# A change to a kernel

A Trainium2 kernel in raw Bass. Each change is traced through the code before it is run; then its result is given, and at the end why.

## The inputs

From the reference program:

~~~python
kernel_name = 'mk_recurrent_d1_jaxref_r4_da2846'
_drawn_inputs = setup_inputs
def setup_inputs(seed: int=0):
    np.random.seed(seed)
    _w = jnp.asarray
    def _L0_attn_setup():
        import jax, jax.numpy as jnp
        import numpy as np
        D_IN = 512
        D_OUT = 512
        NUM_HEADS = 16
        HEAD_DIM = D_OUT // NUM_HEADS
        BLOCK_SIZE = 512
        BATCH = 4
        key = jax.random.key(seed)
        k_x, k_q, k_k, k_v, k_o = jax.random.split(key, 5)
        scale = 1.0 / np.sqrt(D_IN)
        return {'x': jax.random.normal(k_x, (BATCH, BLOCK_SIZE, D_IN), dtype=jnp.float32), 'Wq': jax.random.normal(k_q, (D_OUT, D_IN), dtype=jnp.float32) * scale, 'Wk': jax.random.normal(k_k, (D_OUT, D_IN), dtype=jnp.float32) * scale, 'Wv': jax.random.normal(k_v, (D_OUT, D_IN), dtype=jnp.float32) * scale, 'Wo': jax.random.normal(k_o, (D_OUT, D_OUT), dtype=jnp.float32) * scale}
    _L0_attn_in = _L0_attn_setup()
    def _L0_ffn_setup():
        import jax, jax.numpy as jnp
        import numpy as np
        B, S, D, H = (4, 512, 512, 2048)
        def fwht(x):
            orig_shape = x.shape
            n = orig_shape[-1]
            x = x.reshape(-1, n)
            h = 1
            while h < n:
                xb = x.reshape(-1, n // (2 * h), 2, h)
                a = xb[:, :, 0, :]
                b = xb[:, :, 1, :]
                x = jnp.stack([a + b, a - b], axis=2).reshape(-1, n)
                h *= 2
            scale = jnp.asarray(1.0 / np.sqrt(n), dtype=x.dtype)
            return (x * scale).reshape(orig_shape)
        key = jax.random.key(seed)
        kx, k1, k2, k3 = jax.random.split(key, 4)
        x = jax.random.normal(kx, (B, S, D), dtype=jnp.float32)
        W1 = jax.random.normal(k1, (H, D), dtype=jnp.float32) * (1.0 / np.sqrt(D))
        W2 = jax.random.normal(k2, (D, H), dtype=jnp.float32) * (1.0 / np.sqrt(H))
        W3 = jax.random.normal(k3, (H, D), dtype=jnp.float32) * (1.0 / np.sqrt(D))
        return {'x': x, 'W1': W1, 'W2': W2, 'W3': W3}
    _L0_ffn_in = _L0_ffn_setup()
    _d = {'L0_attn_x': _L0_attn_in['x'], 'L0_attn_Wq': _L0_attn_in['Wq'], 'L0_attn_Wk': _L0_attn_in['Wk'], 'L0_attn_Wv': _L0_attn_in['Wv'], 'L0_attn_Wo': _L0_attn_in['Wo'], 'L0_ffn_W1': _L0_ffn_in['W1'], 'L0_ffn_W2': _L0_ffn_in['W2'], 'L0_ffn_W3': _L0_ffn_in['W3']}
    _x0 = _d['L0_attn_x']
    _d['L0_attn_x'] = jax.random.normal(jax.random.fold_in(jax.random.key(seed), 1), (2, 1024, 512), dtype=_x0.dtype)
    del _x0
    return _d
def setup_inputs(seed=0):
    import zlib
    import numpy as np
    out = dict(_drawn_inputs(seed))
    spreads = {}
    factors = {}
    for name, (base, spread) in spreads.items():
        noise = np.random.default_rng([zlib.crc32(name.encode()), seed]).standard_normal(out[name].shape)
        drawn = base * np.exp(spread * noise) if base else spread * noise
        out[name] = jnp.asarray(drawn.astype(out[name].dtype))
    for name, factor in factors.items():
        out[name] = (out[name] * factor).astype(out[name].dtype)
    return out
~~~

## The kernel

This version passes the check below. Parts that the changes do not touch are left out, as marked.

~~~python
import concourse.bass as bass
from concourse import mybir
from contextlib import ExitStack
import itertools
F32 = mybir.dt.float32
F32R = mybir.dt.float32r
F16 = mybir.dt.float16
BF16 = mybir.dt.bfloat16
ALU = mybir.AluOpType
ACT = mybir.ActivationFunctionType
AX = mybir.AxisListType
P = 128
B, S, D = 2, 1024, 512
HID = 2048
NH, DH = 16, 32
KT = D // P
JT = HID // P
NT = S // P
W = 512
NC = S // W
TPC = W // P
SCALE = float(DH) ** -0.5
# ... lines 23 to 33 left out
NS = len(STEPS)
MAX_ORDER = [7, 0, 5, 1, 6, 2, 4, 3]
NE = 4
SLOTS = NH * NS
# ... lines 38 to 42 left out
MT_AT = 7
NARROW_LAST = (3,)
V_TOP = 1024.0
# ... lines 46 to 52 stand in the diff
WV_AT = {9: (0, 1), 10: (2, 3)}
MAX_BEFORE = {1: [0], 2: [1, 2], 3: [3, 4], 4: [5, 6], 5: [7]}
MT_BEFORE = 7
NB = 4
GROUPS = 4
LAST_SLAB_AT = 4
GMM = 3 * KT
FFN_SHARE = [4, 5, 4, 3, 5, 3, 4, 4, 4, 3, 5, 4]
X_PARTS = [(0, 1), (1, 2), (2, 3), (3, 4), (4, 6), (6, 8)]
# ... lines 62 to 68 stand in the diff
NORM_AT = [(1, 0), (2, 0)]
FFN_ALL = NH * GROUPS * GMM
def ffn_upto(g):
    even, last = SLOTS - NS, SLOTS + 2
    if g < even:
        return FFN_PRE + (g + 1) // NS * GROUPS * GMM + sum(FFN_SHARE[:(g + 1) % NS])
    done = FFN_PRE + even * GROUPS * GMM // NS
    return min(FFN_ALL, done + (FFN_ALL - done) * (g + 1 - even) // (last + 1 - even))
def ffn_slot(i):
    return next(g for g in range(-1, SLOTS + DRAIN) if ffn_upto(g) > i)
def build(nc, x, wq, wk, wv, wo, w1w3, w2, hadamard, out):
# ... lines 80 to 83 left out
    with ctx:
        def sb(name, shape, dt, stack=ctx):
            return stack.enter_context(nc.sbuf_tensor(name, shape, dt))
        def bank(name, banks=1):
            return ctx.enter_context(nc.psum_tensor(name, [P, banks, W], F32))
        def sem(name):
            return ctx.enter_context(nc.semaphore(name))
        ident = sb("ident", [P, P], F32)
        had_r = sb("had_r", [P, P], F32R)
        v_scale = sb("v_scale", [P, D], F32)
        v_unscale = sb("v_unscale", [P, KT], F32)
        causal = sb("causal", [P, S], BF16)
        with ExitStack() as r:
            wv_raw = sb("wv_raw", [P, KT, D], F32, r)
            wht_mid = sb("wht_mid", [P, JT, P], F32, r)
        ctx_nat = sb("ctx_nat", [P, NT, D], F32)
        w13 = sb("w13", [P, 2, D], F32)
        stage = [sb(f"stage{i}", [P, D], F32) for i in range(3)]
        stats = sb("stats", [P, NT, 6], F32)
        mv = sb("mv", [P, NT, 2], F32)
        var, std, rstd, tmp = (sb(n, [P, NT], F32) for n in ("var", "std", "rstd", "tmp"))
        w13_ssq = sb("w13_ssq", [P, JT], F32)
        w13_pow, w13_scale, w13_half, w13_unscale = (
            sb(n, [P, JT], F32) for n in ("w13_pow", "w13_scale", "w13_half", "w13_unscale"))
        with ExitStack() as r:
            hidden = sb("hidden", [P, JT, S], F32, r)
        w_hi = [sb(f"w{m}_hi", [P, KT, D], F32R) for m in range(3)]
        w_lo = [sb(f"w{m}_lo", [P, KT, D], F32R) for m in range(3)]
# ... lines 112 to 118 left out
        with ExitStack() as r:
# ... lines 120 to 131 left out
            ones_r = sb("ones_r", [P, P], F32R, r)
            qk_lo3 = sb("qk_lo3", [P, W], F32R, r)
            sb("room_before_x", [P, 2 * D - 2 * NT - 3 * P - W], F32, r)
# ... lines 135 to 137 left out
            with ExitStack() as q:
                qk_hi = [sb(f"qk_hi{i}", [P, W], F32R, q) for i in range(NB)]
                qk_lo = [*(sb(f"qk_lo{i}", [P, W], F32R, q) for i in range(NB - 1)), qk_lo3]
                had = sb("had", [P, P], F32, q)
# ... lines 142 to 148 stand in the diff
        q_st = [t[:, 0, :] for t in qk_st]
        k_st = [t[:, 1, :] for t in qk_st]
        g_hi, g_lo = [sb("g_hi0", [P, JT // 2, D], F32R)], [sb("g_lo0", [P, JT // 2, D], F32R)]
        ct_hi = [sb(f"ct_hi{i}", [P, KT, P], F32R) for i in range(2)]
        ct_lo = [sb(f"ct_lo{i}", [P, KT, P], F32R) for i in range(2)]
        g_hi.append(sb("g_hi1", [P, JT // 2, D], F32R))
        g_lo.append(sb("g_lo1", [P, JT // 2, D], F32R))
# ... lines 156 to 161 left out
        M = bank("m", 2)
        X = bank("xs")
        O = bank("o")
        const_ready = sem("const_ready")
        had_in = sem("had_in")
        phase_done = sem("phase_done")
        x_loaded = [sem(f"x_loaded{i}") for i in range(len(X_PARTS))]
        weight_in = [sem(f"weight_in{i}") for i in range(5)]
        w2_in = [sem(f"w2_in{i}") for i in range(5)]
        split_hi, split_lo = sem("split_hi"), sem("split_lo")
        stats_done, mv_done, var_done, sqrt_done, newton = (
            sem(n) for n in ("stats_done", "mv_done", "var_done", "sqrt_done", "newton"))
        xn_done, xt_ps, xt_hi_done, xt_lo_done = (
            sem(n) for n in ("xn_done", "xt_ps", "xt_hi_done", "xt_lo_done"))
        proj_ps, proj_hi_done, proj_lo_done = (sem(n) for n in ("proj_ps", "proj_hi_done", "proj_lo_done"))
        wv_in, wv_abs, bound_ps, v_scale_step, unscale_ps, unscale_done = (
            sem(n) for n in ("wv_in", "wv_abs", "bound_ps", "v_scale_step", "unscale_ps", "unscale_done"))
        wv_scaled, wv_hi_done, wv_lo_done = sem("wv_scaled"), sem("wv_hi_done"), sem("wv_lo_done")
        wo_in, wo_hi_done, wo_lo_done = sem("wo_in"), sem("wo_hi_done"), sem("wo_lo_done")
        qk_stored = [sem(f"qk_stored{i}") for i in range(NB)]
        wht_loaded = [sem(f"wht_loaded{i}") for i in range(2)]
        wht_step, wht_stored = sem("wht_step"), sem("wht_stored")
        ones_ready, ssq_ready = sem("ones_ready"), sem("ssq_ready")
        stack_in = [sem(f"stack_in{i}") for i in range(3)]
        max_ps, max_done, mt_ps, m_hi_done, m_lo_done, m_in = (
            sem(n) for n in ("max_ps", "max_done", "mt_ps", "m_hi_done", "m_lo_done", "m_in"))
        scores_ps, exp_done, mask_done, p_hi_done, p_lo_done, pv_done = (
            sem(n) for n in ("scores_ps", "exp_done", "mask_done", "p_hi_done", "p_lo_done", "pv_done"))
        max_begun, mask_begun = sem("max_begun"), sem("mask_begun")
# ... lines 191 to 197 stand in the diff
        ct_ps, ct_hi_done, ct_lo_done, attn_ps, attn_done = (
            sem(n) for n in ("ct_ps", "ct_hi_done", "ct_lo_done", "attn_ps", "attn_done"))
        w2_hi, w2_lo = ([v[:].rearrange("p k c -> p (k c)")[:, i * D:(i + 1) * D] for i in range(2)]
                        for v in (h_hi[1], h_lo[1]))
        had_ready, w2_hi_done, w2_lo_done = sem("had_ready"), sem("w2_hi_done"), sem("w2_lo_done")
        had_ps, g_hi_done, g_lo_done, g_stored = (
            sem(n) for n in ("had_ps", "g_hi_done", "g_lo_done", "g_stored"))
        g_in = [sem(f"g_in{i}") for i in range(2)]
        h_hi_done = [sem(f"h_hi_done{i}") for i in range(2)]
        h_lo_done = [sem(f"h_lo_done{i}") for i in range(2)]
        h_used = [sem(f"h_used{i}") for i in range(2)]
        silu_t, silu_s = sem("silu_t"), sem("silu_s")
        silu_a = [sem(f"silu_a{i}") for i in range(2)]
        x_again = [sem(f"x_again{i}") for i in range(2)]
        y_done = [sem(f"y_done{i}") for i in range(2)]
        y_stored = [sem(f"y_stored{i}") for i in range(2)]
        block = ctx.enter_context(nc.Block())
        NQ = 2 * KT
        def split_no(b, i):
            return b * NQ + i
        raw = [*(t[:] for t in stage), w13[:, 0, :], w13[:, 1, :]]
        def weights_loaded(b, i):
            return (b * len(range(i % 5, NQ, 5)) + i // 5 + 1) * 16
        def begin_at_one(e, *counters):
            for s in counters:
                e.sem_inc(s, 1)
        def after(e, s, count):
            if count > 0:
                e.wait_ge(s, count)
# ... lines 227 to 230 left out
        QK_GROUPS = ([(c, m, o) for c in range(NC - 1) for m in range(2) for o in range(KT)]
                     + [(NC - 1, m, o) for o in range(KT) for m in range(2)])
        NQK = len(QK_GROUPS)
        NG = NQK + NT
        FIRST_HEAD_GROUP = NQK - 2 * KT + 1
        FIRST_STACK = FIRST_HEAD_GROUP + 2
        def group_bank(g):
            return (F[0], O if g < NQK else SB[0], X if g < NQK else O, F[1])[g % 4][:, 0, :]
# ... lines 239 to 245 stand in the diff
            need, end = max(c * W, k * P), (c + 1) * W
            return min(need, end - 2 * P), need, end
        def max_parts(t):
            half = (t + 1) * P // 2
            if t >= TPC:
                return M[:].rearrange("p b w -> p (b w)")[:, W - half:W + half], [(0, half), (half, 2 * half)]
            return X[:, 0, 0:(t + 1) * P], [(0, (t + 1) * P)]
# ... lines 253 to 279 left out
        for q in range(0, SLOTS, TPC):
            at = min(q // NS * NS + CTX_AT[q % NS // TPC], SLOTS + 2)
            CTX_PLAN.setdefault(at, []).append((q, q + TPC))
        MT_PLAN = {NS * (j - 1) + MT_AT: j for j in range(1, NH)}
# ... lines 284 to 290 left out
        def _(sp):
# ... lines 292 to 297 left out
            def load_first(b):
                xv = x[b].rearrange("(t p) d -> p t d", p=P)
                def load_part(i):
                    at = slice(*X_PARTS[i])
                    sp.dma_start(xb[:, at, :], xv[:, at, :]).then_inc(x_loaded[i], 16)
# ... lines 303 to 321 left out
            def project(b):
# ... lines 323 to 326 left out
                sp.dma_start(wv_raw[:], wv.rearrange("(k p) d -> p k d", p=P)).then_inc(wv_in, 16)
                if b == 0:
                    load_slab(1)
                for g, (c, m, o) in enumerate(QK_GROUPS):
                    sp.wait_ge(proj_lo_done, b * NG + g + 1)
                    for part, src in enumerate((qk_hi, qk_lo)):
                        sp.dma_start(qk_parts[2 * m + part, o * P:(o + 1) * P, c * W:(c + 1) * W].bitcast(F32),
                                     src[g % NB][:].bitcast(F32)).then_inc(qk_stored[g % NB], 16)
# ... lines 335 to 340 stand in the diff
                        for i in range(NB):
                            sp.wait_ge(qk_stored[i], (b * (NQK // NB) + (FIRST_HEAD_GROUP - i) // NB + 1) * QK_STORES)
# ... lines 343 to 346 left out
                        load_stack(sp, b * NH + 1)
                for i in range(NB):
# ... lines 349 to 354 stand in the diff
                if n % NH == 0:
                    sp.wait_ge(split_lo, split_no(n // NH, 5))
                sp.dma_start(w13[:], w1w3[n % NH]).then_inc(w13_in, 16)
# ... lines 358 to 362 left out
            def heads(b):
                n0 = b * NH
                for j in range(NH):
                    n = n0 + j
# ... lines 367 to 372 stand in the diff
                    if b == 0 and j == LAST_SLAB_AT - 1:
                        store_slab(2)
                        load_slab(3)
                    if b == 0 and j == LAST_SLAB_AT + 8:
                        store_slab(D // P - 1)
                sp.wait_ge(w13_lo_done, 4 * (n0 + NH))
                for half in range(2):
                    after(sp, wo_lo_done, b * KT + 2 * half if half else 0)
# ... lines 381 to 383 left out
                if b == 0:
                    sp.wait_ge(wht_stored, D // P * 16)
# ... lines 386 to 390 left out
            def load_w2b(a):
                sp.dma_start(raw[a % 5], w2b_dram[a]).then_inc(w2_in[a % 5], 16)
            def tail(b):
                if b == 0:
                    for a in range(0, JT, 2):
# ... lines 396 to 399 left out
                        half, at = divmod(a, JT // 2)
# ... lines 401 to 443 left out
        def _(pool):
# ... lines 445 to 452 left out
            def slab_step(s, st, half, part):
# ... lines 454 to 471 left out
                if n > 1:
                    at = (slice(None), slice(part * n // 2, (part + 1) * n // 2))
                    o, a, c = dv[at][:, :, half, :], sv[at][:, :, 0, :], sv[at][:, :, 1, :]
                else:
                    at = slice(part * h * P // 2, (part + 1) * h * P // 2)
# ... lines 477 to 483 left out
            def mask(q):
                pool.wait_ge(exp_done, q + 1)
# ... lines 486 to 488 left out
                                   channel_multiplier=-1).then_inc(mask_done, 1)
# ... lines 490 to 496 stand in the diff
                pool.tensor_tensor(w13_lo[n % 2][at], w13[at], w13_hi[n % 2][at], ALU.subtract
# ... lines 498 to 512 left out
            def heads(b):
                for j in range(NH):
                    n = b * NH + j
                    for s in range(TPC):
                        mask(n * NS + s)
                    if j > 0:
# ... lines 519 to 525 stand in the diff
                    mask(n * NS + 2 * TPC)
                    combine(n, 0)
# ... lines 528 to 535 left out
            for b in range(B):
# ... lines 537 to 539 left out
                if b == 0:
                    pool.memset(ones_r[:].bitcast(F32), 1.0).then_inc(ones_ready, 1)
                    pool.memset(w13_ssq[:], 0.0).then_inc(ssq_ready, 1)
# ... lines 543 to 552 left out
        def _(act):
            def split_weight(b, i):
                act.wait_ge(weight_in[i % 5], weights_loaded(b, i))
                act.activation(w_hi[i // KT][:, i % KT, :], raw[i % 5], ACT.Copy).then_inc(split_hi, 1)
# ... lines 557 to 563 left out
            def xt(b, t):
# ... lines 565 to 567 left out
                act.activation(xt_hi[:, :, t * P:(t + 1) * P], xt_bank(t).rearrange("p (k c) -> p k c", k=KT),
                               ACT.Copy).then_inc(xt_hi_done, 1)
            def x16(b, t):
                act.wait_ge(xt_lo_done, b * NT + t + 1)
                act.activation(x16_hi[:, :, t * P:(t + 1) * P], xt_bank(t).rearrange("p (k c) -> p k c", k=KT),
                               ACT.Copy, scale=X_TOP).then_inc(x16_hi_done, 1)
            def project(b):
                def qk(g):
                    act.wait_ge(proj_ps, b * NG + g + 1)
                    if b > 0 or g >= NB:
                        act.wait_ge(qk_stored[g % NB], (b * NQK + g) // NB * QK_STORES)
                    act.activation(qk_hi[g % NB][:], group_bank(g), ACT.Copy,
                                   scale=SCALE if QK_GROUPS[g][1] == 0 else 1.0).then_inc(proj_hi_done, 1)
# ... lines 581 to 587 left out
                for g in range(NQK):
# ... lines 589 to 594 left out
                    for t in XT_AFTER.get(g, ()):
                        xt(b, t)
                    if g - 1 in WV_AT:
                        for kt in WV_AT[g - 1]:
# ... lines 599 to 607 stand in the diff
                for t in range(NT):
                    g = NQK + t
# ... lines 610 to 617 stand in the diff
                act.wait_ge(scores_ps, q + 1)
                after(act, p_lo_done, q - NE + 1)
                act.activation(expd[q % NE][:, 0:end - need], SB[q % 2][:, 0, need - start:end - start],
                               ACT.Exp).then_inc(exp_done, 1)
            def probs_hi(q):
                n, s = divmod(q, NS)
                _, need, end = score_cols(*STEPS[s])
                act.wait_ge(exp_done, q + 1)
# ... lines 626 to 630 left out
            def copy_o(n, c):
                act.wait_ge(pv_done, n * NS + (NS if c else TPC))
                after(act, ctx_done, (n - 1) * NC + c + 1)
                act.activation(o_sb[c][:], O[:, 0, 0:TPC * VN].rearrange("p (t v) -> p t v", v=VN), ACT.Copy
                               ).then_inc(o_copied, 1)
            def tanh(n, c):
                act.wait_ge(ffn_ps, n * GROUPS + 2 * c + 1)
                if n == 3 * KT and c == 0:
# ... lines 639 to 661 stand in the diff
                n0 = b * NH
                act.preload_act_table(ACT.Exp)
                act.wait_ge(split_lo, split_no(b, NQ))
                for i in range(NB):
                    act.wait_ge(qk_stored[i], (b + 1) * (NQK // NB) * QK_STORES)
                for g in range(SLOTS + DRAIN):
# ... lines 668 to 674 left out
                    if 1 <= g <= SLOTS:
                        probs_hi(n0 * NS + g - 1)
# ... lines 677 to 684 stand in the diff
                        maxima_hi(n0 + MT_PLAN[g - 1])
                    if 0 <= g - SLOTS - CT_AT - 1 < 2:
                        ct_high(b, g - SLOTS - CT_AT - 1)
            def ct_high(b, t):
# ... lines 689 to 691 left out
                act.activation(ct_hi[t % 2][:], ct_bank(t).rearrange("p (k c) -> p k c", k=KT),
                               ACT.Copy).then_inc(ct_hi_done, 1)
            def tail(b):
                def hidden_hi(t, halves=(0, 1)):
                    for i in halves:
                        act.wait_ge(h_used[i], 1 + t + b * NT)
                        act.activation(h_hi[i][:], hidden[:, i * (JT // 2):(i + 1) * (JT // 2), bass.ds(t * P, P)],
                                       ACT.Copy).then_inc(h_hi_done[i], 1)
                def w2_high(a):
# ... lines 701 to 703 left out
                    act.activation(w2_hi[a % 2], raw[a % 5], ACT.Copy).then_inc(w2_hi_done, 1)
                def attn_copy(t):
                    act.wait_ge(attn_ps, b * NT + t + 1)
                    act.activation(ctx_nat[:, t, :], M[:, t % 2, :], ACT.Copy).then_inc(attn_done, 1)
# ... lines 708 to 754 left out
        def _(dve):
# ... lines 756 to 794 left out
            def normalise(b, half):
                tiles, c = range(half * TPC, (half + 1) * TPC), slice(half * TPC, (half + 1) * TPC)
# ... lines 797 to 814 left out
            def xt(b, t):
                dve.wait_ge(xt_hi_done, b * NT + t + 1)
                at = (slice(None), slice(None), slice(t * P, (t + 1) * P))
                dve.tensor_tensor(xt_lo[at], xt_bank(t).rearrange("p (k c) -> p k c", k=KT),
                                  xt_hi[at].bitcast(F32), ALU.subtract).then_inc(xt_lo_done, 1)
            def x16(b, t):
                dve.wait_ge(x16_hi_done, x16_no(b, t))
                at = (slice(None), slice(None), slice(t * P, (t + 1) * P))
# ... lines 823 to 829 stand in the diff
                                  ALU.logical_shift_right, ALU.bitwise_and).then_inc(w13_scale_step, 1)
                dve.wait_ge(w13_scale_step, 5 * n + 1)
                dve.tensor_scalar(scale, power, 0x7F800000, 0, ALU.bitwise_xor, ALU.bitwise_or
                                  ).then_inc(w13_scale_step, 1)
                dve.tensor_scalar(w13_half[at], w13_pow[at], 2.0 ** 49 / X_TOP, None, ALU.mult
                                  ).then_inc(w13_scale_step, 1)
                dve.scalar_tensor_tensor(w13_unscale[at], w13_pow[at], 2.0 ** 100 / X_TOP ** 2, w13_pow[at], ALU.mult,
                                         ALU.mult).then_inc(w13_scale_step, 1)
                dve.wait_ge(w13_scale_step, 5 * n + 2)
                dve.tensor_scalar(w13_scale[at], w13_scale[at], 2.0 ** -51, 2.0 ** 76, ALU.mult, ALU.min
                                  ).then_inc(w13_scale_step, 1)
            def project(b):
                def qk(g):
                    dve.wait_ge(proj_hi_done, b * NG + g + 1)
                    ps, hi = group_bank(g), qk_hi[g % NB][:].bitcast(F32)
                    dve.scalar_tensor_tensor(qk_lo[g % NB][:], ps, SCALE if QK_GROUPS[g][1] == 0 else 1.0, hi,
                                             ALU.mult, ALU.subtract).then_inc(proj_lo_done, 1)
# ... lines 847 to 854 left out
                for g in range(NQK):
# ... lines 856 to 860 left out
                        normalise(b, 1)
                    for t in XT_AFTER.get(g, ()):
# ... lines 863 to 870 stand in the diff
                                wv_absolute(kt)
                        if g == BOUND_AFTER:
                            scale_of_v(0)
                            scale_of_v(1)
                        if g == NQK - 1:
# ... lines 876 to 882 left out
                for t in range(NT):
                    heads_of = lambda v: v.rearrange("p (h d) -> p h d", h=NH)
                    for r in MAX_BEFORE.get(t, []):
                        maxima(b * NH, r)
                    g = NQK + t
# ... lines 888 to 893 stand in the diff
                    if t == MT_BEFORE - 1:
                        maxima_lo(b * NH)
                for r in range(FIRST_MAX_AT.count(None)):
                    maxima(b * NH + 1, r)
            def maxima(n, r):
                t = MAX_ORDER[r]
# ... lines 900 to 903 left out
                dve.tensor_tensor_reduce(out=bank, in0=bank,
                                         in1=causal[:, S - width:S], scale=1.0, scalar=LOWEST, op0=ALU.add,
                                         op1=ALU.max, accum_out=mx[n % 2][:, t:t + 1]).then_inc(max_done, 1)
# ... lines 907 to 932 left out
                                         ).then_inc(gate_done, 1)
# ... lines 934 to 940 stand in the diff
                n0 = b * NH
                for g in range(SLOTS + DRAIN):
                    j, s = divmod(g, NS)
                    for jm, r in MAX_PLAN.get(g - 1, []):
# ... lines 945 to 951 left out
                    for jf, c, m in GROUP_PLAN.get(g - 1, []):
                        if m == 0:
# ... lines 954 to 965 stand in the diff
                dve.wait_ge(ct_hi_done, b * NT + t + 1)
# ... lines 967 to 1035 left out
        def _(pe):
# ... lines 1037 to 1052 left out
            def project(b):
# ... lines 1054 to 1075 left out
                def group(g):
                    if g >= 4:
                        pe.wait_ge(proj_lo_done, b * NG + g - 3)
# ... lines 1079 to 1081 left out
                    if g < NQK:
                        c, m, r = QK_GROUPS[g]
                        pe.wait_ge(xt_lo_done, b * NT + (c + 1) * TPC)
                        pe.wait_ge(split_lo, split_no(b, (m + 1) * KT))
                    else:
                        t, m = g - NQK, 2
                        pe.wait_ge(wv_lo_done, (b + 1) * KT)
# ... lines 1089 to 1103 left out
                for g in range(2, NG):
                    if g - NQK in MAX_BEFORE:
                        pe.wait_ge(proj_lo_done, b * NG + NQK)
                        pe.wait_ge(unscale_done, 1)
                        for r in MAX_BEFORE[g - NQK]:
                            maxima(b * NH, r)
                    if g - NQK == MT_BEFORE:
                        transpose_maxima(b * NH)
                    group(g)
                    for t in XT_AFTER.get(g, ()):
                        transpose_xn(b, t)
                    if b == 0 and g == BOUND_AFTER:
# ... lines 1116 to 1122 stand in the diff
                pe.wait_ge(proj_lo_done, (b + 1) * NG - 3)
                ffn(b * NH, 0, FFN_PRE)
            def bound_of_v():
# ... lines 1126 to 1128 left out
                for kt in range(KT):
                    pe.wait_ge(wv_abs, kt + 1)
                    pe.matmul(M[:, 0, :], ones_r[:], w_lo[2][:, kt, :], start=kt == 0, stop=kt == KT - 1
                              ).then_inc(bound_ps, 1)
            def transpose_v_scale():
                pe.wait_ge(v_scale_step, 2)
                pe.wait_ge(x16_lo_done, x16_no(0, 7))
                for kt in range(KT):
# ... lines 1137 to 1145 stand in the diff
                if r == 0:
                    pe.wait_ge(stack_in[n % NH % 3], stacks_loaded(n))
                if r == 1:
# ... lines 1149 to 1156 stand in the diff
                                   start=True, stop=True)
                mm.then_inc(max_ps, 1)
            def transpose_maxima(n):
                pe.wait_ge(max_done, (n + 1) * NT)
                pe.transpose(X[0:NT, 0, 0:P], mx[n % 2][:], ident[:]).then_inc(mt_ps, 1)
# ... lines 1162 to 1170 left out
            def context(q):
# ... lines 1172 to 1174 left out
                if s == 0 and n % NH == 0:
                    pe.wait_ge(proj_lo_done, (n // NH + 1) * NG)
# ... lines 1177 to 1180 left out
                for t in range(need // P, end // P):
                    at = t * P - need
# ... lines 1183 to 1188 left out
            def ffn(n, first, end):
                for i in range(first, end):
# ... lines 1191 to 1195 left out
                    if g == 1 and k == 0 and n % NH == 0:
                        pe.wait_ge(proj_lo_done, (n // NH + 1) * NG)
# ... lines 1198 to 1202 left out
                    if k == GMM - 1:
                        mm.then_inc(ffn_ps, 1)
            def heads(b):
                n0 = b * NH
                pe.wait_ge(ones_ready, 4 * (b + 1) + 1)
                pe.wait_ge(proj_lo_done, (b + 1) * NG - 2)
                def some_ffn(at, upto):
                    while at < upto:
                        j, i = divmod(at, GROUPS * GMM)
                        end = min(GROUPS * GMM, i + upto - at)
                        ffn(n0 + j, i, end)
                        at += end - i
                for g in range(SLOTS + DRAIN):
                    last = g % NS in NARROW_LAST
                    if g < SLOTS and not last:
                        scores(n0 * NS + g)
# ... lines 1219 to 1226 stand in the diff
                        scores(n0 * NS + g)
                    for first, end in CTX_PLAN.get(g, []):
                        for q in range(first, end):
# ... lines 1230 to 1235 stand in the diff
                        pe.wait_ge(max_done, (n0 + NH) * NT)
                        pe.wait_ge(m_lo_done, n0 + NH)
                        for t in range(2):
                            transpose_ctx(b, t)
            def transpose_ctx(b, t):
                if t == 2:
                    pe.wait_ge(exp_done, (b + 1) * NH * NS)
# ... lines 1243 to 1307 left out
def kernel(L0_attn_x, L0_attn_Wq, L0_attn_Wk, L0_attn_Wv, L0_attn_Wo, L0_ffn_W1, L0_ffn_W2, L0_ffn_W3):
# ... lines 1309 to 1311 left out
    def tiles(w):
# ... lines 1313 to 1323 left out
        "w1w3": np.ascontiguousarray(np.stack([tiles(L0_ffn_W1), tiles(L0_ffn_W3)], axis=2)),
# ... lines 1325 to 1334 left out
~~~

## The check

Each version is built for the chip and then run in the instruction-level simulator with its race detector on. The run must end, and the outputs must be finite and agree with the reference within bounds. A version can fail by a data race, a semaphore race, a deadlock, NaN or inf, wrong values, a read of memory that it has not written, or a refusal by the build. The simulator fills memory that was never written with NaN and refuses most reads of bytes that still belong to an earlier tile. The race detector takes semaphore waits and drains, with what follows from them, as order. Queue order serves between TensorE's matmuls and transposes, except in the row-tile case below; on another engine it does not order a compute instruction's write after an earlier compute instruction's read, whatever the distance. It also counts as data races, when nothing orders them, two engines on one PSUM bank and 32-partition quadrant, reads included; two matmuls from different row tiles of one tiling mode into one bank and quadrant; and two Pool instructions in which different Q7 cores both read or both write the same 16 partitions, the cores being counted from each operand's start partition. A wait on an engine's compute instruction covers its earlier compute instructions. Most reads of SBUF or PSUM bytes last written under another tensor's name are refused, padding included.

## Change 1, to the kernel above

~~~diff
--- before.py
+++ after.py
@@ -46,7 +46,7 @@
 LOWEST = -3e38
 CTX_AT = [7, 10, 15]
 COPY_AT = [8, 4]
-SUM_AT, SUM_PS_AT, W13_AT = 0, 2, 3
+SQUARES_AT, W13_AT = 5, 2
 WO_AT = [1, 2, 7, 9]
 WV_ABS_AFTER = {5: (0, 1), 6: (2, 3)}
 BOUND_AFTER = 8
@@ -62,7 +62,9 @@
 XT_AFTER = {4: (4,), 5: (5,), 6: (6, 7)}
 X16_AFTER = {2: (0,), 3: (1,), 4: (2, 3), 7: (6, 7), 8: (4,), 9: (5,)}
 X16_ORDER = [t for g in sorted(X16_AFTER) for t in X16_AFTER[g]]
-SUM_AFTER, SUM_PS_AFTER = 2 * KT, 3 * KT + 1
+SCAN_AFTER = {10: (0, 1), 13: (2, 3)}
+SQUARES_AFTER = {13: (0, 1), 15: (2, 3)}
+SCAN_FIRST, SCAN_GROUP = 4, 3
 SPLIT_WK_AFTER, ROOT_AFTER = 1, 2
 BUSY_FIRST, BUSY_LAST = 42, 6
 STATS_AT = [(0, 1), (1, 1)]
@@ -142,7 +144,8 @@
             w13_hi = [w13_hi0, sb("w13_hi1", [P, 2, D], F16, r)]
             w13_lo = [w13_lo0, sb("w13_lo1", [P, 2, D], F16, r)]
             expd = [*stage, sb("expd3", [P, W], F32, r)]
-            sb("room_before_o", [P, 13 * P], F32, r)
+            scan = sb("scan", [P, 2, D], F32, r)
+            sb("room_before_o", [P, 5 * P], F32, r)
             o_sb = [sb(f"o_sb{i}", [P, TPC, VN], F32, r) for i in range(NC)]
             rden = [sb(f"rden{i}", [P, TPC], F32, r) for i in range(NC)]
             qk_st.insert(0, sb("qk_st0", [P, 2, S], F32R, r))
@@ -191,7 +194,7 @@
         o_copied, rden_done, sum_done, ctx_done = (
             sem(n) for n in ("o_copied", "rden_done", "sum_done", "ctx_done"))
         x16_hi_done, x16_lo_done = sem("x16_hi_done"), sem("x16_lo_done")
-        w13_scaled, w13_sum, w13_sum_ps, w13_scale_step = sem("w13_scaled"), sem("w13_sum"), sem("w13_sum_ps"), sem("w13_scale_step")
+        w13_scaled, w13_sum, w13_sum_ps, w13_scale_step, scan_in = sem("w13_scaled"), sem("w13_sum"), sem("w13_sum_ps"), sem("w13_scale_step"), sem("scan_in")
         w13_in, w13_hi_done, w13_lo_done = sem("w13_in"), sem("w13_hi_done"), sem("w13_lo_done")
         ffn_ps, tanh_done, gate_done, hidden_done = (
             sem(n) for n in ("ffn_ps", "tanh_done", "gate_done", "hidden_done"))
@@ -239,7 +242,15 @@
         def xt_bank(t):
             return (SB[0][:, 0, :], SB[1][:, 0, :], M[:, 0, :], M[:, 1, :])[t % 4]
         def w13_sum_bank(n):
-            return M[:, 0, W - 1:W] if n == 0 else X[:, 0, W - 1:W]
+            return X[:, 0, W - len(scan_groups[n]):W]
+        scan_groups = [range(SCAN_FIRST)] + [range(t, t + SCAN_GROUP) for t in range(SCAN_FIRST, NH, SCAN_GROUP)]
+        SUM_PLAN = {scan_groups[n][-1] - SCAN_FIRST: n for n in range(1, len(scan_groups))}
+        def scan_tile(t):
+            return ctx_nat[:, 2 * t:2 * t + 2, :] if t < SCAN_FIRST else scan[:]
+        def tiles_of(n):
+            return slice(scan_groups[n][0], scan_groups[n][-1] + 1)
+        def scale_steps(t):
+            return 5 * next(n + 1 for n, tiles in enumerate(scan_groups) if t in tiles)
         def x16_no(b, t):
             return b * NT + X16_ORDER.index(t) + 1
         def score_cols(c, k):
@@ -335,6 +346,9 @@
                     if b == 0 and g in SLABS:
                         step, slab = SLABS[g]
                         step(slab)
+                    if b == 0:
+                        for t in SCAN_AFTER.get(g, ()):
+                            scan_w13(t)
                     if g == KT:
                         load_w13(b * NH)
                     if g == FIRST_STACK:
@@ -349,6 +363,10 @@
                     sp.wait_ge(qk_stored[i], (b + 1) * (NQK // NB) * QK_STORES)
                 load_w13(b * NH + 1)
                 store_maxima(b * NH)
+            def scan_w13(t):
+                if t > SCAN_FIRST:
+                    sp.wait_ge(w13_sum, t)
+                sp.dma_start(scan_tile(t), w1w3[t]).then_inc(scan_in, 16)
             def load_w13(n):
                 after(sp, w13_lo_done, 4 * n)
                 after(sp, wo_lo_done, n // NH * KT)
@@ -367,6 +385,8 @@
                     if j + 2 < NH:
                         after(sp, scores_ps, n * NS)
                         load_stack(sp, n + 2)
+                        if b == 0 and j + SCAN_FIRST < NH:
+                            scan_w13(j + SCAN_FIRST)
                         load_w13(n + 2)
                     if j + 1 < NH:
                         store_maxima(n + 1)
@@ -490,7 +510,7 @@
             def w13_low(n, piece):
                 pool.wait_ge(w13_hi_done, n + 1)
                 at = (slice(None), piece // 2, slice(piece % 2 * (D // 2), (piece % 2 + 1) * (D // 2)))
-                if piece % 2 == 0:
+                if piece % 2 == 0 and n % NH > 0:
                     pool.tensor_scalar(w13[:, piece // 2, :], w13[:, piece // 2, :], w13_scale[:, n % NH:n % NH + 1],
                                        None, ALU.mult).then_inc(w13_scaled, 1)
                 pool.wait_ge(w13_scaled, 2 * n + piece // 2 + 1)
@@ -519,7 +539,7 @@
                         combine(n - 1, 1)
                     if j + 1 < NH:
                         for piece in range(4):
-                            pool.wait_ge(exp_done, n * NS + 5 + piece)
+                            pool.wait_ge(exp_done, n * NS + 4 + piece)
                             w13_low(n + 1, piece)
                     if n < 2:
                         late_steps(1)
@@ -599,9 +619,9 @@
                             split_wv(b, kt)
                     for t in X16_AFTER.get(g, ()):
                         x16(b, t)
-                    if b == 0 and g == SUM_AFTER:
-                        w13_squares(0)
-                w13_high(b * NH)
+                    if b == 0:
+                        for t in SQUARES_AFTER.get(g, ()):
+                            w13_squares(t)
                 if b == 0:
                     act.wait_ge(had_in, 16)
                     act.activation(had_r[:], had[:], ACT.Copy).then_inc(had_ready, 1)
@@ -610,8 +630,16 @@
                     act.wait_ge(proj_ps, b * NG + g + 1)
                     act.activation(vparts[:, t, :, 0:DH], group_bank(g).rearrange("p (h d) -> p h d", h=NH),
                                    ACT.Copy).then_inc(proj_hi_done, 1)
+                    if t == 1:
+                        scale_first(b * NH)
+                        w13_high(b * NH)
                     if t == MT_BEFORE - 1:
                         maxima_hi(b * NH)
+            def scale_first(n):
+                act.wait_ge(w13_in, (n + 1) * 16)
+                act.wait_ge(w13_scale_step, scale_steps(0))
+                for m in range(2):
+                    act.activation(w13[:, m, :], w13[:, m, :], ACT.Copy, scale=w13_scale[:, 0:1]).then_inc(w13_scaled, 1)
             def exp(q):
                 c, k = STEPS[q % NS]
                 start, need, end = score_cols(c, k)
@@ -639,23 +667,27 @@
                     act.wait_ge(wht_step, D // P * 16)
                 if n == 3 * KT + 2 and c == 0:
                     act.wait_ge(wht_stored, D // P * 16)
-                after(act, w13_scale_step, 5 * (n + 1) if n < NH else 0)
+                after(act, w13_scale_step, scale_steps(n) if n < NH else 0)
                 act.activation(hidden_part(n, c), F[0][:], ACT.Tanh, scale=w13_half[:, n % NH:n % NH + 1]).then_inc(tanh_done, 1)
             def w13_squares(n):
-                act.wait_ge(w13_in, (n + 1) * 16)
+                act.wait_ge(scan_in, (n + 1) * 16)
                 act.wait_ge(ssq_ready, 1)
-                after(act, ffn_ps, (n - 1) * GROUPS)
-                act.activation(w13_hi[n % 2][:], w13[:], ACT.Square, accum_out=w13_ssq[:, n:n + 1]
-                               ).then_inc(w13_sum, 1)
+                act.activation(scan_tile(n), scan_tile(n), ACT.Square, accum_out=w13_ssq[:, n:n + 1]).then_inc(w13_sum, 1)
             def w13_high(n):
                 if n < NH:
-                    act.wait_ge(w13_scale_step, 5 * (n + 1))
+                    act.wait_ge(w13_scale_step, scale_steps(n))
                 act.wait_ge(w13_in, (n + 1) * 16)
                 after(act, ffn_ps, (n - 1) * GROUPS)
-                act.activation(w13_hi[n % 2][:], w13[:], ACT.Copy, scale=w13_scale[:, n % NH:n % NH + 1]
-                               ).then_inc(w13_hi_done, 1)
+                if n % NH == 0:
+                    act.wait_ge(w13_scaled, 2 * n + 2)
+                    act.activation(w13_hi[n % 2][:], w13[:], ACT.Copy).then_inc(w13_hi_done, 1)
+                else:
+                    act.activation(w13_hi[n % 2][:], w13[:], ACT.Copy, scale=w13_scale[:, n % NH:n % NH + 1]
+                                   ).then_inc(w13_hi_done, 1)
             def maxima_hi(n):
                 act.wait_ge(mt_ps, n + 1)
+                if n - 1 in SUM_PLAN:
+                    act.wait_ge(w13_sum_ps, SUM_PLAN[n - 1] + 1)
                 after(act, m_in, n * 32)
                 act.activation(m_hi[:], X[0:NT, 0, 0:P], ACT.Copy, scale=-1.0).then_inc(m_hi_done, 1)
             def heads(b):
@@ -677,8 +709,8 @@
                     for jf, c, m in GROUP_PLAN.get(g - 1, []):
                         if m == 0:
                             tanh(n0 + jf, c)
-                    if b == 0 and s == SUM_AT and j + 1 < NH:
-                        w13_squares(j + 1)
+                    if b == 0 and s == SQUARES_AT and j + SCAN_FIRST < NH:
+                        w13_squares(j + SCAN_FIRST)
                     if s == W13_AT and j + 1 < NH:
                         w13_high(n0 + j + 1)
                     if g - 1 in MT_PLAN:
@@ -823,7 +855,7 @@
                 dve.scalar_tensor_tensor(x16_lo[at], xt_bank(t).rearrange("p (k c) -> p k c", k=KT), X_TOP,
                                          x16_hi[at], ALU.mult, ALU.subtract).then_inc(x16_lo_done, 1)
             def scale_of_w13(n):
-                at = (slice(None), slice(n, n + 1))
+                at = (slice(None), tiles_of(n))
                 power, scale = (v[at].bitcast(mybir.dt.int32) for v in (w13_pow, w13_scale))
                 dve.wait_ge(w13_sum_ps, n + 1)
                 dve.tensor_scalar(power, w13_sum_bank(n).bitcast(mybir.dt.int32), 1, 0x7F800000,
@@ -863,8 +895,6 @@
                         xt(b, t)
                     for t in X16_AFTER.get(g, ()):
                         x16(b, t)
-                    if b == 0 and g == SUM_PS_AFTER:
-                        scale_of_w13(0)
                     if b == 0:
                         if g in WV_ABS_AFTER:
                             for kt in WV_ABS_AFTER[g]:
@@ -888,6 +918,8 @@
                     dve.wait_ge(proj_hi_done, b * NG + g + 1)
                     dve.tensor_tensor(vparts[:, t, :, DH:2 * DH], heads_of(group_bank(g)), vparts[:, t, :, 0:DH],
                                       ALU.subtract).then_inc(proj_lo_done, 1)
+                    if b == 0 and t == 0:
+                        scale_of_w13(0)
                     if t in ONES_AFTER:
                         dve.memset(k_st[ONES_AFTER.index(t)][STACK:STACK + 2, :].bitcast(F32), 1.0
                                    ).then_inc(ones_ready, 1)
@@ -934,7 +966,7 @@
             def hide(n, c):
                 dve.wait_ge(gate_done, n * NC + c + 1)
                 dve.wait_ge(ffn_ps, n * GROUPS + 2 * c + 2)
-                after(dve, w13_scale_step, 5 * (n + 1) if n < NH else 0)
+                after(dve, w13_scale_step, scale_steps(n) if n < NH else 0)
                 dve.scalar_tensor_tensor(hidden_part(n, c), hidden_part(n, c), w13_unscale[:, n % NH:n % NH + 1],
                                          F[1][:], ALU.mult, ALU.mult).then_inc(hidden_done, 1)
             def heads(b):
@@ -954,12 +986,12 @@
                             gate(n0 + jf, c)
                         else:
                             hide(n0 + jf, c)
-                    if b == 0 and s == SUM_PS_AT and j + 1 < NH:
-                        scale_of_w13(j + 1)
                     if g - 1 in WO_PLAN:
                         split_wo(b, WO_PLAN[g - 1])
                     if g - 1 in MT_PLAN:
                         maxima_lo(n0 + MT_PLAN[g - 1])
+                        if b == 0 and MT_PLAN[g - 1] - 1 in SUM_PLAN:
+                            scale_of_w13(SUM_PLAN[MT_PLAN[g - 1] - 1])
                     if 0 <= g - SLOTS - CT_AT - 1 < 2:
                         ct_low(b, g - SLOTS - CT_AT - 1)
             def ct_low(b, t):
@@ -1116,7 +1148,8 @@
                         bound_of_v()
                     if b == 0 and g == 3 * KT:
                         transpose_v_scale()
-                    if b == 0 and g == SUM_PS_AFTER:
+                    if b == 0 and g == NQK:
+                        pe.wait_ge(proj_lo_done, NQK - 1)
                         sum_of_squares(0)
                 for r in range(FIRST_MAX_AT.count(None)):
                     maxima(b * NH + 1, r)
@@ -1137,9 +1170,8 @@
                     mm = pe.transpose(M[:, 1, kt * P:(kt + 1) * P], v_scale[:, kt * P:(kt + 1) * P], ident[:])
                 mm.then_inc(unscale_ps, 1)
             def sum_of_squares(n):
-                pe.wait_ge(w13_sum, n + 1)
-                after(pe, max_done, n * NT + MAX_ORDER.index(1) + 1 if n else 0)
-                pe.matmul(w13_sum_bank(n), ones_r[:].bitcast(F32), w13_ssq[:, n:n + 1], start=True, stop=True
+                pe.wait_ge(w13_sum, scan_groups[n][-1] + 1)
+                pe.matmul(w13_sum_bank(n), ones_r[:].bitcast(F32), w13_ssq[:, tiles_of(n)], start=True, stop=True
                           ).then_inc(w13_sum_ps, 1)
             def maxima(n, r):
                 t, q, k = MAX_ORDER[r], q_st[n % NH % 3], k_st[n % NH % 3]
@@ -1149,8 +1181,10 @@
                     after(pe, m_lo_done, n)
                 else:
                     after(pe, max_done, n * NT + r - 1)
-                if t == 2 and 0 < n < NH:
-                    pe.wait_ge(w13_scale_step, 5 * n + 1)
+                if r == 1 and n == 0:
+                    pe.wait_ge(w13_scale_step, 1)
+                if r == 1 and n - 2 in SUM_PLAN:
+                    pe.wait_ge(w13_scale_step, 5 * SUM_PLAN[n - 2] + 1)
                 bank, parts = max_parts(t) if t else (X[:, 0, 0:2 * P], [(0, 2 * P)])
                 for at, end in parts:
                     mm = pe.matmul(bank[:, at:end], q[0:STACK, t * P:(t + 1) * P], k[0:STACK, at:end],
@@ -1219,8 +1253,6 @@
                     at = ffn_upto(g - 1)
                     kept = 1 if g in CTX_PLAN and g < SLOTS else 0
                     some_ffn(at, ffn_upto(g) - kept)
-                    if b == 0 and g % NS == SUM_PS_AT and g // NS + 1 < NH:
-                        sum_of_squares(g // NS + 1)
                     for jm, r in MAX_PLAN.get(g, []):
                         maxima(n0 + jm, r)
                     if g < SLOTS and last:
@@ -1230,6 +1262,8 @@
                             context(n0 * NS + q)
                     if g in MT_PLAN:
                         transpose_maxima(n0 + MT_PLAN[g])
+                        if b == 0 and MT_PLAN[g] - 1 in SUM_PLAN:
+                            sum_of_squares(SUM_PLAN[MT_PLAN[g] - 1])
                     some_ffn(ffn_upto(g) - kept, ffn_upto(g))
                     if g == SLOTS + CT_AT:
                         pe.wait_ge(ctx_done, (n0 + NH - 1) * NC + 1)
~~~

### Trace

1. Hunks in order.
- Constants: `SUM_AT, SUM_PS_AT` give way to `SQUARES_AT = 5`; `SCAN_AFTER`, `SQUARES_AFTER`, `SCAN_FIRST = 4` and `SCAN_GROUP = 3` are new.
- SBUF: `scan` [P,2,D] F32 is new; `room_before_o` shrinks from 13P to 5P.
- Semaphore: one new `scan_in`.
- Helpers: `w13_sum_bank` moves to the top columns of X; `scan_groups`, `SUM_PLAN`, `scan_tile`, `tiles_of`, `scale_steps` are new.
- SP: `scan_w13` in project (tiles 0 to 3) and in heads (tile j+4).
- Pool: no scaling by `w13_low` when n % NH == 0; the piece waits start one exp earlier.
- ACT: `w13_squares` works on scan tiles; `scale_first` is new; `w13_high` and `maxima_hi` get new waits.
- DVE: `scale_of_w13` is called per group, at new places.
- PE: `sum_of_squares` is called per group; `maxima` gets new waits on `w13_scale_step`.

2. Space. `scan` takes 2·512·4 = 4096 bytes per partition and the room loses 8·128·4 = 4096. `o_sb` stays where it was, so there is no growth.

3. Group tables. The groups are 0–3, 4–6, 7–9, 10–12, 13–15. `SUM_PLAN` is {2:1, 5:2, 8:3, 11:4}. FFN_SHARE has 12 entries and the NS slots index it, so NS = 12. Tile 6 is squared at j = 2, s = 5. The sum runs at slot 2·NS+7, where `MT_PLAN` gives 3. `w13_high(4)` comes at j = 3, s = 2, after DVE's `scale_of_w13(1)`. Last trip: tile 15 is squared at j = 11, s = 5, summed at s = 7, and first used by `w13_high(13)` at j = 12. The counts agree.

4. X bank for group 0. NQK = 8 + 8 = 16. In the project phase X serves g % 4 == 2, last at g = 14. PE waits `pe.wait_ge(proj_lo_done, NQK - 1)`, that is 15, which covers DVE's read of group 14. The next writer of X is `maxima(0, 1)` (t = 0), held by `pe.wait_ge(w13_scale_step, 1)`. Only the first DVE instruction of `scale_of_w13` reads the bank, so that wait covers the read.

5. X bank for later groups. PE transposes the maxima, then writes X[:, 0, 509:512]. Can ACT read X during that matmul? `act.wait_ge(w13_sum_ps, SUM_PLAN[n - 1] + 1)` closes it. PE's return to X is `maxima(4, 1)`, which waits for 5·1+1 = 6 steps, the first step of group 1. That fits.

6. `scale_first`. ACT waits `w13_in` and five scale steps, writes both halves in place and increments `w13_scaled` twice. `w13_high(0)` waits 2, and Pool's `w13_low(0)` waits `w13_hi_done` and then 1 and 2. For n = 16, ACT adds increments 33 and 34 after `w13_in` 17, and that load waits `w13_lo_done` 64, after Pool's last scaling. The two incrementing engines are ordered.

7. Scan tiles 0 to 3 in memory. `ctx_nat` (16384 bytes) starts where the closed stack held `wv_raw` (8192) and `wht_mid` (8192). Tiles 0 and 1 cover `wv_raw`; tiles 2 and 3 cover `wht_mid`. Is `wv_raw` dead when SP issues tiles 0 and 1 after g = 10? SP has waited `proj_lo_done` 11 by then. `split_wv` for kt 2 and 3 is called at ACT's g = 11. Its operand, and the writer behind `wv_scaled`, are in lines left out, as are the waits of `SLABS`. A data race here is possible and cannot be settled.

8. The `scan` tile. It lies at byte 6144 of the area that `qk_hi3` and `qk_lo0` held. SP issues tile 4 only after its waits on all `qk_stored` and `proj_lo_done`. Tile 5 and later wait `w13_sum` ≥ t, so the previous square has finished. `project(1)` rewrites the area after the chain through `w13_sum_ps`. This closes.

9. The semaphore `scan_in`. SP at g = 10 runs `for t in SCAN_AFTER.get(g, ())` with t = 0 and t = 1. `if t > SCAN_FIRST` skips the wait for both. Two DMAs, each with `.then_inc(scan_in, 16)`, are thus issued back to back. ACT's `w13_squares(0)` waits `act.wait_ge(scan_in, (n + 1) * 16)`, that is 16.

10. Can something other than DMA 0 meet the 16? The Trainium skill's page on DMA bandwidth and descriptors says that up to 16 engines finish independently, each adding one, and that completion is not FIFO per issuing engine. It warns that two DMAs in flight on one semaphore let a wait for the first pass on the second's increments. Here 10 increments from tile 0 and 6 from tile 1 meet the 16 while part of tile 0 is still missing.

11. Does another wait separate them? Between tiles 0 and 1 SP executes nothing. ACT has no wait that implies tile 0 landed: `ssq_ready` comes from a Pool memset, and the printed `proj_ps` and `qk_stored` waits count other work. Tiles 2 and 3 follow at g = 13 with no wait on `scan_in` or `w13_sum` for the first pair, so `w13_squares(1)` (32) and `w13_squares(2)` (48) are exposed too. Only the wait for 64 of tile 3 names all four.

12. Do the other streams share a semaphore this way? `x_loaded`, `weight_in` and `stack_in` have one per part or slot, and `w13_in` is serialised by `w13_lo_done`. `qk_stored` waits cover both DMAs of a group. `scan_in` in the project phase is the exception. From tile 4 on there is one DMA in flight at a time, because ACT has waited for tile 3's full 64 before tile 4's load, which SP issues behind `store_maxima(0)`, and each later load waits `w13_sum`.

13. Weighing. The ambiguous wait on `scan_in` follows from printed lines on every schedule: the issuing code never orders tile 0's increments before tile 1's. The overlap with `wv_raw` would come slightly earlier but rests on omitted lines. The remaining hunks close. The forecast is a semaphore race on `scan_in` at the first `w13_squares`, with a data race as the alternative report.

Verdict before the run: it fails with a semaphore race (chance of passing: 12 in 100).

### Result

The version failed with a data race.

~~~text
RaceCondition: Single-core race (core 0)
WRITE(ctx_nat) without proper synchronization with prior op READ(wv_raw) which is Activation instruction #38, but this WRITE is only synchronized with Activation instructions through #37. The current op is SDMA packets on HWDGE queue of SP (qSPDynamicHW) engines 0,1,2,3,4,5,6,7,8,9,10,11,12,13,14,15 (#42 on engine 0).
Prior Instruction I-2575 : ACT Activation wait:S[wv_scaled]>=1 out=[dt.float32r@w2_hi_set:[[2048, 128], [1, 512]]] in=[dt.float32@wv_raw_set:[[2048, 128], [1, 512]], 0, 1, 0] func=ActivationFunctionType.Copy  update:S[wv_hi_done]++1
Current Instruction I-113 :  SP DMACopy out=[dt.float32@ctx_nat_set:[[4096, 128], [1, 1024]]] in=[dt.float32@w1w3_set:[[1024, 128], [1, 1024]]] queue=qSPDynamicHW mode=Copy oob_is_err=True cce_op=AluOpType.bypass single_packet=False ant_dge_precooked=True  update:S[scan_in]+=16
~~~

## Trying a fix

Step 7 found this overlap: Activation #38 reads `wv_raw` while SP's first scan DMA overwrites it as `ctx_nat`. The repair must put the loads after `wv_lo_done` 4. It also mends step 9's shared `scan_in`, and leaves `wht_mid`, whose last use is unprinted, alone by reusing tile 0's place.

~~~diff
--- before.py
+++ after.py
@@ -63,6 +63,6 @@
 X16_AFTER = {2: (0,), 3: (1,), 4: (2, 3), 7: (6, 7), 8: (4,), 9: (5,)}
 X16_ORDER = [t for g in sorted(X16_AFTER) for t in X16_AFTER[g]]
-SCAN_AFTER = {10: (0, 1), 13: (2, 3)}
-SQUARES_AFTER = {13: (0, 1), 15: (2, 3)}
+SCAN_AFTER = {15: (0, 1, 2, 3)}
+SQUARES_AFTER = {15: (0, 1, 2, 3)}
 SCAN_FIRST, SCAN_GROUP = 4, 3
 SPLIT_WK_AFTER, ROOT_AFTER = 1, 2
@@ -247,5 +247,5 @@
         SUM_PLAN = {scan_groups[n][-1] - SCAN_FIRST: n for n in range(1, len(scan_groups))}
         def scan_tile(t):
-            return ctx_nat[:, 2 * t:2 * t + 2, :] if t < SCAN_FIRST else scan[:]
+            return ctx_nat[:, 0:2, :] if t < SCAN_FIRST else scan[:]
         def tiles_of(n):
             return slice(scan_groups[n][0], scan_groups[n][-1] + 1)
@@ -365,5 +365,7 @@
                 store_maxima(b * NH)
             def scan_w13(t):
-                if t > SCAN_FIRST:
+                if t == 0:
+                    sp.wait_ge(wv_lo_done, KT)
+                else:
                     sp.wait_ge(w13_sum, t)
                 sp.dma_start(scan_tile(t), w1w3[t]).then_inc(scan_in, 16)
~~~

`wv_lo_done` 4 should cover every use of `wv_raw`, and each later load waits for the previous square, so one `scan_in` DMA is in flight at a time. Loading only after group 15 lets SP store every group that ACT needs first, and ACT squares after its last projection copy, so no cycle shows. The risk is an unprinted dependency of the `wv` split on later work, or a second fault in the scale or X bank waits. Chance of passing: 75 in 100.

The patched version passed the check.

The pass confirms that the race is gone and no hidden second fault stopped the run (not run on a chip). The patch cures the overlap. It gives up paired loads and the early squares. No run tested the `scan_in` or `wht_mid` hunk alone. Nor does a run tell the new wait from the later place: after group 15 SP has waited for `proj_lo_done` 16, which already covers ACT's trips g = 10 and 11, while the reads behind `wv_lo_done` are in left-out lines. "must put the loads after `wv_lo_done` 4": other bytes would also do. "after its last projection copy": only the last Q/K copy; V copies follow.

## Why change 1 failed

The rule, from the check: a write must be ordered after another engine's earlier read, whatever name the bytes carry. Before the change, no printed line of the projection wrote `ctx_nat`, so no write of `ctx_nat` there had to wait for the reads of `wv_raw`. A chip could be harmed too: the Trainium skill's architecture page says engines are synchronised only by semaphores, and the DMA may overwrite Wv before ACT reads it.

The trace in hindsight. Step 7 reached the right place and left it open. It looked only at kt 2 and 3 at g = 11. The printed `if g - 1 in WV_AT` and `WV_AT` put kt 0 and 1 in ACT's trip g = 10, after that trip's copy, and `proj_lo_done` 11 reaches back only to that copy. No wait in the printed SP path before the load names `wv_hi_done` or `wv_lo_done`. Following the count back to the ACT instruction that feeds it would have shown the gap.

Step 13 then wrongly ranked this below `scan_in`: the operand of `split_wv` is indeed left out, but the counts that leave ACT's later calls unordered are printed. The argument of steps 9 to 11 holds, yet no run reported that fault, because the data race was met first. The patched version does not have it: every load after tile 0 waits for `w13_sum` ≥ t, so a load's increments come after the wait on the previous load. The possible overlap of tiles 2 and 3 with a live `wht_mid` was never tested either.

To carry over. When a new DMA writes bytes that alias another tensor, trace its wait back to the exact instruction on each reading engine, and check that the last read comes at or before that instruction, and not later in the same loop trip or in a following one.
